# A change to a kernel

A Trainium2 kernel in raw Bass. Each change is traced through the code before it is run; then its result is given, and at the end why.

## The inputs

From the reference program:

~~~python
kernel_name = 'mk_prb_d1_jaxref_r4_2f3741'
_drawn_inputs = setup_inputs
def setup_inputs(seed: int=0):
    np.random.seed(seed)
    _w = jnp.asarray
    def _L0_attn_setup():
        import jax, jax.numpy as jnp
        import numpy as np
        B, N, C, H = (8, 1024, 256, 16)
        D = C // H
        EPS = 1e-12
        def _l2norm(x):
            n = jnp.sqrt(jnp.sum(x * x, axis=-1, keepdims=True))
            return x / jnp.maximum(n, EPS)
        key = jax.random.key(seed)
        ks = jax.random.split(key, 5)
        return {'x': jax.random.normal(ks[0], (B, N, C), dtype=jnp.float32), 'qkv_w': jax.random.normal(ks[1], (C, 3 * C), dtype=jnp.float32) * 0.02, 'qkv_b': jax.random.normal(ks[2], (3 * C,), dtype=jnp.float32) * 0.02, 'proj_w': jax.random.normal(ks[3], (C, C), dtype=jnp.float32) * 0.02, 'proj_b': jax.random.normal(ks[4], (C,), dtype=jnp.float32) * 0.02}
    _L0_attn_in = _L0_attn_setup()
    def _L0_ffn_setup():
        import jax, jax.numpy as jnp
        import numpy as np
        HIDDEN = 256
        INTER = 1024
        key = jax.random.key(seed)
        k1, k2, k3, k4, k5 = jax.random.split(key, 5)
        hidden_states = jax.random.normal(k1, (4, 512, HIDDEN), dtype=jnp.float32)
        W1 = jax.random.normal(k2, (HIDDEN, INTER), dtype=jnp.float32) * (1.0 / np.sqrt(HIDDEN))
        b1 = jax.random.normal(k3, (INTER,), dtype=jnp.float32) * 0.02
        W2 = jax.random.normal(k4, (INTER, HIDDEN), dtype=jnp.float32) * (1.0 / np.sqrt(INTER))
        b2 = jax.random.normal(k5, (HIDDEN,), dtype=jnp.float32) * 0.02
        return {'hidden_states': hidden_states, 'W1': W1, 'b1': b1, 'W2': W2, 'b2': b2}
    _L0_ffn_in = _L0_ffn_setup()
    _d = {'L0_attn_x': _L0_attn_in['x'], 'L0_attn_qkv_w': _L0_attn_in['qkv_w'], 'L0_attn_qkv_b': _L0_attn_in['qkv_b'], 'L0_attn_proj_w': _L0_attn_in['proj_w'], 'L0_attn_proj_b': _L0_attn_in['proj_b'], 'L0_ffn_W1': _L0_ffn_in['W1'], 'L0_ffn_b1': _L0_ffn_in['b1'], 'L0_ffn_W2': _L0_ffn_in['W2'], 'L0_ffn_b2': _L0_ffn_in['b2']}
    _x0 = _d['L0_attn_x']
    _d['L0_attn_x'] = jax.random.normal(jax.random.fold_in(jax.random.key(seed), 1), (8, 1024, 256), dtype=_x0.dtype)
    del _x0
    return _d
def setup_inputs(seed=0):
    import zlib
    import numpy as np
    out = dict(_drawn_inputs(seed))
    spreads = {}
    factors = {'L0_attn_proj_b': 6.418, 'L0_ffn_b1': 8.0, 'L0_ffn_b2': 6.418}
    for name, (base, spread) in spreads.items():
        noise = np.random.default_rng([zlib.crc32(name.encode()), seed]).standard_normal(out[name].shape)
        drawn = base * np.exp(spread * noise) if base else spread * noise
        out[name] = jnp.asarray(drawn.astype(out[name].dtype))
    for name, factor in factors.items():
        out[name] = (out[name] * factor).astype(out[name].dtype)
    return out
~~~

## The kernel

This version passes the check below. Parts that the changes do not touch are left out, as marked.

~~~python
from contextlib import ExitStack
import numpy as np
import concourse.bass as bass
import concourse.mybir as mybir
F32, F32R = mybir.dt.float32, mybir.dt.float32r
ACT = mybir.ActivationFunctionType
ALU = mybir.AluOpType
AXIS = mybir.AxisListType
P = 128
BATCHES, TOKENS, C = 8, 1024, 256
HEADS = 16
D = C // HEADS
INTER = 1024
HALF = TOKENS // 2
TILES = HALF // P
PAIR = 2
PAIRS = TILES // PAIR
KC = C // P
JC = INTER // P
LN_EPS = 1e-5
NORM_EPS = 1e-12
RING = 4
PARTS = JC // 2
AHEAD = 2
BLOCK = 32
GROUPS = P // BLOCK
MOVES = GROUPS * GROUPS
def build(nc, x, qkv_w, qkv_b, proj_w, proj_b, w1, b1, w2, b2, out):
    x_halves = x.rearrange("b (u a p e) c -> (b u) p a (e c)", u=2, a=PAIRS, e=PAIR)
    out_halves = out.rearrange("b (u a p e) c -> (b u) p a (e c)", u=2, a=PAIRS, e=PAIR)
    x_blocked = x.rearrange("b (u f j) (q c) -> (b u) q j f c", u=2, j=BLOCK, q=GROUPS)
    out_blocked = out.rearrange("b (u f j) (q c) -> (b u) q j f c", u=2, j=BLOCK, q=GROUPS)
    ctx = ExitStack()
    with ctx:
        def sb(name, shape, dtype=F32):
            return ctx.enter_context(nc.sbuf_tensor(name, shape, dtype))
        def bank(name):
            return ctx.enter_context(nc.psum_tensor(name, [P, 512], F32))
        def sem(name):
            return ctx.enter_context(nc.semaphore(name))
        w1_hi, w1_lo = (sb(f"w1_{n}", [P, KC, INTER], F32R) for n in ("hi", "lo"))
        w2_hi, w2_lo = (sb(f"w2_{n}", [P, JC, KC, P], F32R) for n in ("hi", "lo"))
        wqk_hi, wqk_lo = (sb(f"wqk_{n}", [P, KC, 2 * C], F32R) for n in ("hi", "lo"))
        wv_hi, wv_lo = (sb(f"wv_{n}", [P, KC, C], F32R) for n in ("hi", "lo"))
        proj_hi, proj_lo = (sb(f"proj_{n}", [P, KC, C], F32R) for n in ("hi", "lo"))
        bias_out = sb("bias_out", [P, C])
        ident = sb("ident", [P, P])
        raise_signs = sb("raise_signs", [P, P])
        head_mask = sb("head_mask", [P, KC, P])
        x_sb = sb("x_sb", [P, 2, TILES, C])
        y_sb = sb("y_sb", [P, 2, TILES, C])
        xn, xn_first = sb("xn", [P, TILES, C]), sb("xn_first", [P, TILES, C])
        xn_hi, xn_lo = (sb(f"xn_{n}", [P, 2, TILES, C], F32R) for n in ("hi", "lo"))
        blocks = sb("blocks", [P, 2, GROUPS, KC, PAIRS, BLOCK, PAIR])
        x_blocks, q_blocks = blocks[:, 0], blocks[:, 1]
        xT_hi, xT_lo = (sb(f"xT_{n}", [P, 2, KC, HALF], F32R) for n in ("hi", "lo"))
        xT_raw = sb("xT_raw", [P, KC, HALF])
        h_hi, h_lo = (sb(f"h_{n}", [P, RING, HALF], F32R) for n in ("hi", "lo"))
        qk_even = sb("qk_even", [P, TILES, 2 * C])
        qk_sq = sb("qk_sq", [P, 2, 2 * C])
        k_hi, k_lo = (sb(f"k_{n}", [P, TILES, C], F32R) for n in ("hi", "lo"))
        qT_hi, qT_lo = (sb(f"qT_{n}", [P, 2, KC, HALF], F32R) for n in ("hi", "lo"))
        g_parts = sb("g_parts", [P, KC, 2, C], F32R)
        g_hi, g_lo = g_parts[:, :, 0, :], g_parts[:, :, 1, :]
        kv = sb("kv", [P, KC, P])
        kv_hi, kv_lo = (sb(f"kv_{n}", [P, KC, P], F32R) for n in ("hi", "lo"))
        m_hi, m_lo = (sb(f"m_{n}", [P, KC, KC, P], F32R) for n in ("hi", "lo"))
        ln_parts = sb("ln_parts", [P, TILES, 6])
        ln_sum, ln_dif, ln_m2, ln_mean = (sb(f"ln_{n}", [P, TILES]) for n in ("sum", "dif", "m2", "mean"))
        ln_v, ln_sd, ln_y0, ln_e, ln_rstd = (sb(f"ln_{n}", [P, TILES]) for n in ("v", "sd", "y0", "e", "rstd"))
        ln_offset = sb("ln_offset", [P, TILES])
        positive = sb("positive", [P, 1])
        qk_v, qk_sd, qk_y0, qk_e, qk_rn = (sb(f"qk_{n}", [P, TILES, 2 * HEADS])
                                           for n in ("v", "sd", "y0", "e", "rn"))
        unread = sb("unread", [P, 1])
        bias_T, bias_T_parts = sb("bias_T", [P, KC]), sb("bias_T_parts", [P, 2, KC])
        y_rows = sb("y_rows", [P, 2, TILES, C])
        w2_raw = sb("w2_raw", [P, JC, C])
        wvp_raw = sb("wvp_raw", [P, 2, KC, C])
        bias_ffn = kv[:].rearrange("p g n -> p (g n)")
        qk_odd = w2_raw[:].rearrange("p j n -> p (j n)").rearrange("p (t n) -> p t n", t=TILES)
        qk = [qk_even[:], qk_odd]
        wqk_raw = qk_even[:, 0:KC, :]
        raise_row = 3 * BLOCK
        raise_rows = qk_sq[0:raise_row + 2].rearrange("p t n -> p (t n)")
        warm = xT_raw[:, 0, 0:P]
        spread_rows = blocks[:].rearrange("p w j k a c b -> p (w j k a c b)")
        qkv_raise, qkv_first = (spread_rows[:, n * 3 * C:(n + 1) * 3 * C] for n in range(2))
        w1_raw = y_sb[:].rearrange("p u t c -> p (u t c)").rearrange("p (k n) -> p k n", k=KC)
        wv_raw, proj_raw = wvp_raw[:, 0], wvp_raw[:, 1]
        q_raw = [y_rows[:, u].rearrange("p t c -> p (t c)").rearrange("p (k n) -> p k n", k=KC) for u in range(2)]
        yT = [xn_first[:].rearrange("p t c -> p (t c)").rearrange("p (k n) -> p k n", k=KC),
              wvp_raw[:].rearrange("p w k n -> p (w k n)").rearrange("p (k n) -> p k n", k=KC)]
        w_bank = [bank(f"w_bank{k}") for k in range(2)]
        v_bank = [bank(f"v_bank{k}") for k in range(2)]
        o_bank = [bank(f"o_bank{k}") for k in range(2)]
        g_bank = bank("g_bank")
        kv_bank = bank("kv_bank")
        first_banks = [o_bank, [g_bank, kv_bank]]
        pair_banks = [o_bank, [g_bank, w_bank[1]]]
        w1_sum = [v_bank[0], kv_bank]
        w1_raise = [None, None, g_bank[:, 2 * P:4 * P], v_bank[1][:, 0:2 * P]]
        kv_raw = kv_bank[:].rearrange("p (g w n) -> p g w n", g=KC, w=2)
        x_loaded = [sem(f"x_loaded{u}") for u in range(2)]
        x_first_loaded = sem("x_first_loaded")
        y_loaded = [sem(f"y_loaded{u}") for u in range(2)]
        w1_loaded = [sem(f"w1_loaded{part}") for part in range(PARTS)]
        w2_loaded = [sem(f"w2_loaded{n}") for n in range(3)]
        wqk_loaded, wvp_loaded = sem("wqk_loaded"), sem("wvp_loaded")
        rows_loaded, bias_o_loaded, bias_T_loaded = sem("rows_loaded"), sem("bias_o_loaded"), sem("bias_T_loaded")
        stored = [sem(f"stored{u}") for u in range(2)]
        const_set = sem("const_set")
        bias_out_ready, bias_T_ready = sem("bias_out_ready"), sem("bias_T_ready")
        w1_raise_ready, qkv_raise_ready = sem("w1_raise_ready"), sem("qkv_raise_ready")
        qkv_rows_loaded = sem("qkv_rows_loaded")
        signs_set, warm_set, raise_rows_cleared = sem("signs_set"), sem("warm_set"), sem("raise_rows_cleared")
        w1_summed, w1_raised, w1_hi_ready, w1_ready = (sem(f"w1_{n}") for n in ("summed", "raised", "hi_ready", "lo_ready"))
        wqk_raised, wqk_hi_ready, wqk_ready = (sem(f"wqk_{n}") for n in ("raised", "hi_ready", "lo_ready"))
        wv_raised = sem("wv_raised")
        w2_hi_ready, w2_ready = sem("w2_hi_ready"), sem("w2_ready")
        wvp_hi_ready, wvp_ready = sem("wvp_hi_ready"), sem("wvp_ready")
        ln_parts_done, ln_sums_done, ln_terms_done = (sem(f"ln_{n}_done") for n in ("parts", "sums", "terms"))
        ln_v_done, ln_sd_done, ln_y0_done, ln_e1_done, ln_e2_done, ln_rstd_done = (
            sem(f"ln_{n}_done") for n in ("v", "sd", "y0", "e1", "e2", "rstd"))
        ln_offset_done, xn_spread = sem("ln_offset_done"), sem("xn_spread")
        xn_done, xn_hi_done, xn_split_done = sem("xn_done"), sem("xn_hi_done"), sem("xn_split_done")
        xn_pair_spread, xn_pair_done = sem("xn_pair_spread"), sem("xn_pair_done")
        xT_pair_ready, xT_pair_hi_done, xT_pair_lo_done = (sem(f"xT_pair_{n}") for n in ("ready", "hi_done", "lo_done"))
        last_y_set = sem("last_y_set")
        x_transposed, x_moved, xT_ready = sem("x_transposed"), sem("x_moved"), sem("xT_ready")
        xT_hi_done, xT_lo_done = sem("xT_hi_done"), sem("xT_lo_done")
        qk_ready, qk_copied, qk_sq_done, qk_ss_done = (sem(f"qk_{n}") for n in ("ready", "copied", "sq_done", "ss_done"))
        qk_v_done, qk_sd_done, qk_y0_done, qk_e1_done, qk_e2_done, qk_rn_done = (
            sem(f"qk_{n}_done") for n in ("v", "sd", "y0", "e1", "e2", "rn"))
        k_done, q_done = sem("k_done"), sem("q_done")
        k_hi_done, k_lo_done = sem("k_hi_done"), sem("k_lo_done")
        g_done = sem("g_done")
        q_transposed, q_moved = sem("q_transposed"), sem("q_moved")
        qT_hi_done, qT_lo_done = sem("qT_hi_done"), sem("qT_lo_done")
        h_ready, h_done, h_lo_done = (sem(n) for n in ("h_ready", "h_done", "h_lo_done"))
        y_ready = sem("y_ready")
        yT_copied, yT_added, yT_spread = (sem(f"yT_{n}") for n in ("copied", "added", "spread"))
        y_done = sem("y_done")
        g_hi_done, g_lo_done, kv_ready = (sem(n) for n in ("g_hi_done", "g_lo_done", "kv_ready"))
        kv_half_done, kv_sum_done, kv_masked, kv_hi_done, kv_done = (
            sem(n) for n in ("kv_half_done", "kv_sum_done", "kv_masked", "kv_hi_done", "kv_done"))
        m_ready, m_hi_done, m_lo_done = sem("m_ready"), sem("m_hi_done"), sem("m_lo_done")
        o_ready, last_o_done = sem("o_ready"), sem("last_o_done")
        def wait(eng, semaphore, count):
            if not (isinstance(count, int) and count <= 0):
                eng.wait_ge(semaphore, count)
        def is_first(s):
            return isinstance(s, int) and s == 0
        def is_second(s):
            return isinstance(s, int) and s == 1
        def is_third(s):
            return isinstance(s, int) and s == 2
        def xn_of(s):
            return xn_first[:] if is_second(s) else y_sb[:, 0] if is_third(s) else xn[:]
        def by_tile(columns):
            return columns.rearrange("f (a p b) -> f a b p", a=PAIRS, b=PAIR)
        def in_pairs(columns):
            return columns.rearrange("f (a b p) -> f a b p", a=PAIRS, b=PAIR)
        def by_pair(tiles):
            return tiles.rearrange("p (a e) c -> p a (e c)", a=PAIRS)
        def by_block(rows):
            return rows.rearrange("p t c -> p (t c)").rearrange("p (f c) -> p f c", c=KC * BLOCK)
        def chunk_columns(j):
            return (slice(None), slice(None), slice(j * P, (j + 1) * P))
        def pair_tokens(a):
            return slice(a * PAIR * P, (a + 1) * PAIR * P)
        def part_columns(part):
            return (slice(None), slice(None), slice(part * 2 * P, (part + 1) * 2 * P))
        def by_chunk(columns):
            return columns.rearrange("p j (m k) -> p j k m", k=KC)
        def part_rows(part):
            return (slice(None), slice(part * 2, (part + 1) * 2))
        def all_batches(eng, opening, half, end, written_out=1):
            opening()
            half(0, 1, 1, False)
            end(0, False)
            with eng.Fori(1, BATCHES - written_out) as b:
                half(b, 2 * b, 0, False)
                half(b, 2 * b + 1, 1, False)
                end(b, False)
            for b in range(BATCHES - written_out, BATCHES):
                half(b, 2 * b, 0, b == BATCHES - 1)
                half(b, 2 * b + 1, 1, b == BATCHES - 1)
                end(b, b == BATCHES - 1)
        block = ctx.enter_context(nc.Block())
        @block.sync
        def _(sp):
            for n, loaded in enumerate((x_first_loaded, x_loaded[0])):
                sp.dma_start(x_sb[:, 0, 2 * n:2 * n + 2, :].rearrange("p e c -> p (e c)"), x_halves[0][:, n]).then_inc(loaded, 16)
            w1_by_chunk = w1.rearrange("(k p) n -> p k n", p=P)
            for part in range(PARTS):
                cols = part_columns(part)
                sp.dma_start(w1_raw[cols], w1_by_chunk[cols]).then_inc(w1_loaded[part], 16)
            w2_by_chunk = w2.rearrange("(j p) n -> p j n", p=P)
            sp.dma_start(w2_raw[:, 0:2], w2_by_chunk[:, 0:2]).then_inc(w2_loaded[0], 16)
            sp.dma_start(wqk_raw, qkv_w[:, 0:2 * C].rearrange("(k p) n -> p k n", p=P)).then_inc(wqk_loaded, 16)
            sp.dma_start(qkv_raise, qkv_b.partition_broadcast(P)).then_inc(qkv_rows_loaded, 16)
            sp.dma_start(qkv_first, qkv_w[0:1, :].rearrange("o n -> (o n)").partition_broadcast(P)).then_inc(qkv_rows_loaded, 16)
            sp.dma_start(w2_raw[:, 2:4], w2_by_chunk[:, 2:4]).then_inc(w2_loaded[1], 16)
            sp.dma_start(by_pair(x_sb[:, 1]), x_halves[1]).then_inc(x_loaded[1], 16)
            sp.dma_start(w2_raw[:, 4:JC], w2_by_chunk[:, 4:JC]).then_inc(w2_loaded[2], 16)
            def load_x(s, u):
                wait(sp, xn_done, s - 1)
                sp.dma_start(by_pair(x_sb[:, u]), x_halves[s]).then_inc(x_loaded[u], 16)
            def load_y(b, u, last):
                wait(sp, stored[u], 16 * GROUPS * b)
                if last and u == 1:
                    sp.dma_start(by_pair(y_sb[:, 1]), x_halves[2 * b + 1]).then_inc(y_loaded[1], 16)
                    return
                for q in range(GROUPS):
                    rows = slice(q * BLOCK, (q + 1) * BLOCK)
                    sp.dma_start(by_block(y_sb[rows, u]), x_blocked[2 * b + u][q]).then_inc(y_loaded[u], 16)
            def store_y(b, u):
                wait(sp, y_done, TILES * (2 * b + u + 1))
                for q in range(GROUPS):
                    rows = slice(q * BLOCK, (q + 1) * BLOCK)
                    sp.dma_start(out_blocked[2 * b + u][q], by_block(y_sb[rows, u])).then_inc(stored[u], 16)
            def move(blocks, to, moved):
                by_row = blocks.rearrange("p j k a c b -> p j (k a) (c b)")
                to_pairs = to.rearrange("f k (a n) -> f (k a) n", a=PAIRS)
                run = BLOCK * PAIR
                for g in range(GROUPS):
                    for j in range(GROUPS):
                        sp.dma_start(to_pairs[j * BLOCK:(j + 1) * BLOCK, :, g * run:(g + 1) * run],
                                     by_row[g * BLOCK:(g + 1) * BLOCK, j]).then_inc(moved, 16)
            def move_q(s, u):
                wait(sp, q_transposed, s + 1)
                if u == 0:
                    wait(sp, y_done, TILES * (s - 1))
                move(q_blocks, q_raw[u], q_moved)
            def move_x(s):
                wait(sp, x_transposed, s - 1)
                move(x_blocks, xT_raw[:], x_moved)
# ... lines 239 to 246 left out
            def opening():
                load_x(4, 0)
                move_x(2)
                move_q(0, 0)
            def half(b, s, u, last):
                move_q(s, u)
                if not last:
                    if not isinstance(b, int) or b < BATCHES - 2:
                        load_x(s + 4, u)
                    move_x(s + 2)
                if u == 0:
                    for stored_half in range(2):
                        store_y(b - 1, stored_half)
                if u == (0 if last else 1):
                    if isinstance(b, int) and b == 0:
                        sp.wait_ge(x_transposed, 1)
                        sp.wait_ge(xn_split_done, 3 * TILES)
                    for loaded_half in range(2):
                        load_y(b, loaded_half, last)
            def end(b, last):
                if not last:
                    return
                rows = out_halves[2 * b + 1]
                sp.wait_ge(last_o_done, 1)
                sp.dma_start(rows[:, 0], y_sb[:, 1, 0:2, :].rearrange("p e c -> p (e c)")).then_inc(stored[1], 16)
                for e in range(PAIR):
                    sp.wait_ge(last_o_done, 2 + e)
                    sp.dma_start(rows[:, 1, e * C:(e + 1) * C], y_sb[:, 1, 2 + e, :]).then_inc(stored[1], 16)
# ... lines 275 to 278 left out
        def _(pool):
            def split_xn(s, u):
                wait(pool, g_done, s - 1)
                wait(pool, xn_hi_done, s + 1)
                for t in range(TILES):
                    if t:
                        wait(pool, xn_split_done, TILES * s + t)
                    nc.gpsimd.tensor_tensor(xn_lo[:, u, t, :], xn_of(s)[:, t, :], xn_hi[:, u, t, :].bitcast(F32),
                                            ALU.subtract).then_inc(xn_split_done, 1)
            def add_last_bias(b):
                pool.wait_ge(y_loaded[1], 16 * (GROUPS * b + 1))
                nc.gpsimd.tensor_tensor(y_sb[:, 1], y_sb[:, 1],
                                        bias_out[:].unsqueeze(1).to_broadcast([P, TILES, C]),
                                        ALU.add).then_inc(last_y_set, 1)
            def add_rows(b, u):
                wait(pool, y_loaded[u], 16 * GROUPS * (b + 1))
                wait(pool, yT_spread, KC * (2 * b + u + 1))
                for t in range(TILES):
                    if t:
                        wait(pool, y_done, TILES * (2 * b + u) + t)
                    nc.gpsimd.tensor_tensor(y_sb[:, u, t, :], y_sb[:, u, t, :], y_rows[:, u, t, :],
                                            ALU.add).then_inc(y_done, 1)
            def w2_low(part):
                rows = part_rows(part)
                pool.wait_ge(w2_hi_ready, part + 1)
                nc.gpsimd.tensor_tensor(w2_lo[rows], by_chunk(w2_raw[rows]), w2_hi[rows].bitcast(F32),
                                        ALU.subtract).then_inc(w2_ready, 1)
            def less_first(cols):
                nc.gpsimd.tensor_tensor(qkv_raise[:, cols], qkv_raise[:, cols], qkv_first[:, cols],
                                        ALU.subtract).then_inc(qkv_raise_ready, 1)
# ... lines 309 to 331 left out
            def opening():
# ... lines 333 to 343 left out
                pool.wait_ge(bias_T_loaded, 32)
                nc.gpsimd.tensor_tensor(bias_T[:], bias_T_parts[:, 0, :], bias_T_parts[:, 1, :], ALU.add).then_inc(bias_T_ready, 1)
                pool.wait_ge(q_done, 1)
                split_xn(1, 1)
                pool.wait_ge(bias_o_loaded, 32)
                nc.gpsimd.tensor_tensor(bias_out[:], bias_out[:], bias_ffn, ALU.add).then_inc(bias_out_ready, 1)
                pool.wait_ge(k_lo_done, 2)
                split_xn(2, 0)
# ... lines 352 to 361 left out
            def half(b, s, u, last):
                if not last:
                    split_xn(s + 2, u)
                elif u == 0:
                    pool.wait_ge(bias_out_ready, 1)
                    add_last_bias(b)
            def end(b, last):
                if not last:
                    add_rows(b, 0)
                    add_rows(b, 1)
            all_batches(pool, opening, half, end)
        @block.scalar
        def _(act):
            def copy(to, what):
                return nc.scalar.activation(to, what, ACT.Copy)
            def ln_sqrt(s):
                wait(act, ln_v_done, s + 1)
                nc.scalar.activation(ln_sd[:], ln_v[:], ACT.Sqrt).then_inc(ln_sd_done, 1)
            def normalise(s, u):
                wait(act, ln_offset_done, s)
                if is_third(s):
                    act.wait_ge(w1_ready, JC)
                elif isinstance(s, int) and s == 3:
                    act.wait_ge(xT_ready, KC)
                    act.wait_ge(xn_split_done, TILES)
# ... lines 387 to 390 left out
                for t in range(TILES):
                    done = nc.scalar.activation(to[:, t, :], x_sb[:, u, t, :], ACT.Identity,
                                                bias=ln_offset[:, t:t + 1], scale=ln_rstd[:, t:t + 1])
                done.then_inc(xn_spread, 1)
                wait(act, xn_spread, s + 1)
                nc.scalar.activation(to[:, :, 0:1], to[:, :, 0:1], ACT.Identity, bias=1.0).then_inc(xn_done, 1)
            def xn_high(s, u):
                wait(act, xn_done, s + 1)
                wait(act, g_done, s - 1)
                copy(xn_hi[:, u], xn_of(s)).then_inc(xn_hi_done, 1)
            def xT_high_pair(a, k):
                if a == 0:
                    act.wait_ge(xT_pair_ready, k + 1)
                else:
                    act.wait_ge(xT_ready, k + 1)
                copy(xT_hi[:, 0, k, pair_tokens(a)], pair_banks[a][k][:, 0:PAIR * P]).then_inc(
                    xT_pair_hi_done if a == 0 else xT_hi_done, 1)
            def xT_high_first(s, u, k):
                wait(act, xT_ready, KC * s + k + 1)
                copy(xT_hi[:, u, k, :], first_banks[u][k][:]).then_inc(xT_hi_done, 1)
            def xT_high(s, u):
                wait(act, x_moved, 16 * MOVES * (s - 1))
                for k in range(KC):
                    copy(in_pairs(xT_hi[:, u, k, :]), by_tile(xT_raw[:, k, :])).then_inc(xT_hi_done, 1)
# ... lines 415 to 426 left out
            def qk_sqrt(s):
                wait(act, qk_v_done, s + 1)
                nc.scalar.activation(qk_sd[:], qk_v[:], ACT.Sqrt).then_inc(qk_sd_done, 1)
            def k_high(s, u):
                wait(act, k_done, s + 1)
                wait(act, g_done, s)
                copy(k_hi[:], qk[u][:, :, C:2 * C]).then_inc(k_hi_done, 1)
            def h_high(s, j):
                wait(act, h_ready, JC * s + j + 1)
                nc.scalar.activation(h_hi[:, j % RING, :], w_bank[j % 2][:], ACT.Relu).then_inc(h_done, 1)
            def qT_high(s, u):
                wait(act, q_moved, 16 * MOVES * (s + 1))
                for k in range(KC):
                    copy(in_pairs(qT_hi[:, u, k, :]), by_tile(q_raw[u][:, k, :])).then_inc(qT_hi_done, 1)
            def yT_out(b, u, k):
                if u == 0:
                    wait(act, y_ready, KC * b + k + 1)
                else:
                    wait(act, o_ready, 2 * KC * b + KC + k + 1)
                wait(act, yT_spread, KC * (2 * b + u - 2) + k + 1)
                nc.scalar.activation(by_tile(yT[u][:, k, :]), in_pairs(o_bank[k][:]), ACT.Identity,
                                     bias=bias_T[:, k:k + 1]).then_inc(yT_copied, 1)
            def g_high(b):
                wait(act, g_done, 2 * b + 2)
                copy(g_hi, g_bank[:].rearrange("p (k n) -> p k n", k=KC)).then_inc(g_hi_done, 1)
            def m_high(b):
                wait(act, m_ready, b + 1)
                copy(m_hi[:], by_chunk(g_bank[:].rearrange("p (g n) -> p g n", g=KC))).then_inc(m_hi_done, 1)
            def w1_high(part):
                cols = part_columns(part)
                if part < 2:
                    act.wait_ge(w1_summed, part + 1)
                    raised_part = w1_sum[part][:].rearrange("p (k n) -> p k n", k=KC)
                else:
                    act.wait_ge(w1_raised, part - 1)
                    raised_part = w1_raw[cols]
                copy(w1_hi[cols], raised_part).then_inc(w1_hi_ready, 1)
            def w2_high(part):
                rows = part_rows(part)
                act.wait_ge(w2_loaded[min(part, 2)], 16)
                copy(w2_hi[rows], by_chunk(w2_raw[rows])).then_inc(w2_hi_ready, 1)
# ... lines 468 to 481 left out
                h_high(0, 1)
                w2_high(1)
                h_high(0, 2)
                w1_high(2)
                w1_high(3)
                act.wait_ge(wqk_raised, 1)
                copy(wqk_hi[:], wqk_raw).then_inc(wqk_hi_ready, 1)
                h_high(0, 3)
                h_high(0, 4)
                ln_sqrt(1)
                qk_out(0, 0, 0)
                normalise(1, 1)
                qk_out(0, 0, 1)
                w2_high(2)
                w2_high(3)
                xn_high(0, 0)
                ln_sqrt(2)
                h_high(0, 5)
                xT_high_first(1, 1, 0)
                xT_high_first(1, 1, 1)
                qk_out(0, 0, 2)
                qk_out(0, 0, 3)
                normalise(2, 0)
                h_high(0, 6)
                qk_sqrt(0)
                h_high(0, 7)
                qk_out(1, 1, 0)
                k_high(0, 0)
                qk_out(1, 1, 1)
                h_high(1, 0)
                qk_out(1, 1, 2)
                xn_high(1, 1)
                h_high(1, 1)
                act.wait_ge(bias_T_ready, 1)
                act.wait_ge(xn_split_done, 2 * TILES)
                yT_out(0, 0, 0)
                yT_out(0, 0, 1)
                qk_out(1, 1, 3)
                xT_high(2, 0)
                qk_sqrt(1)
                h_high(1, 2)
            def half(b, s, u, last):
                ahead = not (last and u == 1)
                if not is_second(s):
                    h_high(s, 2)
                k_high(s, u)
                if is_second(s):
                    xn_high(2, 0)
                h_high(s, 3)
                if ahead:
                    qk_out(s + 1, 1 - u, 0)
                h_high(s, 4)
                if is_second(s):
                    g_high(b)
                if not last:
                    ln_sqrt(s + 2)
                    normalise(s + 2, u)
                if u == 1 and not is_second(s):
                    g_high(b)
                if not last:
                    xn_high(s + 2, u)
                h_high(s, 5)
                if ahead:
                    qk_out(s + 1, 1 - u, 1)
                h_high(s, 6)
                if is_second(s):
                    qT_high(0, 0)
                if ahead:
                    if not is_second(s):
                        qT_high(s, u)
                    qk_out(s + 1, 1 - u, 2)
                if not ahead:
                    m_high(b)
                h_high(s, 7)
                if ahead:
                    qk_out(s + 1, 1 - u, 3)
                    h_high(s + 1, 0)
                    qk_sqrt(s + 1)
                if is_second(s):
                    qT_high(s, u)
                if u == 1 and ahead:
                    m_high(b)
                if ahead:
                    h_high(s + 1, 1)
                    if u == 0:
                        yT_out(b, 0, 0)
                        yT_out(b, 0, 1)
                else:
                    qT_high(s, u)
                if not last and not is_second(s):
                    xT_high(s + 2, u)
            def end(b, last):
                if isinstance(b, int) and b == 0:
                    act.wait_ge(wvp_ready, 2)
                if not last:
                    yT_out(b, 1, 0)
                    yT_out(b, 1, 1)
                    if isinstance(b, int) and b == 0:
                        xT_high(3, 1)
                    return
                act.wait_ge(y_done, TILES * 2 * b + 1)
                for q in range(GROUPS):
                    rows = slice(q * BLOCK, (q + 1) * BLOCK)
                    act.dma_start(out_blocked[2 * b][q], by_block(y_sb[rows, 0])).then_inc(stored[0], 16)
            all_batches(act, opening, half, end)
        @block.vector
        def _(dve):
            def less(to, whole, high):
                return nc.vector.tensor_tensor(to, whole, high.bitcast(F32), ALU.subtract)
            def rsqrt(s, v, sd, y0, e, to, sd_done, y0_done, e1_done, e2_done, to_done):
                wait(dve, sd_done, s + 1)
                nc.vector.reciprocal(y0, sd).then_inc(y0_done, 1)
                wait(dve, y0_done, s + 1)
                nc.vector.tensor_tensor(e, v, y0, ALU.mult).then_inc(e1_done, 1)
                wait(dve, e1_done, s + 1)
                nc.vector.scalar_tensor_tensor(e, e, -0.5, y0, ALU.mult, ALU.mult).then_inc(e2_done, 1)
                wait(dve, e2_done, s + 1)
                nc.vector.scalar_tensor_tensor(to, e, 1.5, y0, ALU.add, ALU.mult).then_inc(to_done, 1)
                wait(dve, to_done, s + 1)
            def variance(s, b, u):
                row_stats(s, b, u)
                moments(s)
            def row_stats(s, b, u):
                first = is_first(s)
                if first:
                    wait(dve, x_first_loaded, 16)
                else:
                    wait(dve, x_loaded[u], 16 * (b + 1))
                for t in range(TILES):
                    if first and t == TILES // 2:
                        wait(dve, x_loaded[0], 16)
                    done = nc.vector.bn_stats(ln_parts[:, t, :], x_sb[:, u, t, :])
                done.then_inc(ln_parts_done, 1)
            def moments(s):
                wait(dve, ln_parts_done, s + 1)
                even, odd = ln_parts[:, :, 0:3], ln_parts[:, :, 3:6]
                nc.vector.tensor_tensor(ln_sum[:], even[:, :, 1], odd[:, :, 1], ALU.add)
                nc.vector.tensor_tensor(ln_dif[:], even[:, :, 1], odd[:, :, 1], ALU.subtract)
                nc.vector.tensor_tensor(ln_m2[:], even[:, :, 2], odd[:, :, 2], ALU.add).then_inc(ln_sums_done, 1)
                wait(dve, ln_sums_done, s + 1)
                nc.vector.tensor_scalar(ln_mean[:], ln_sum[:], 0.5, None, ALU.mult)
                nc.vector.tensor_scalar(ln_m2[:], ln_m2[:], 1.0 / C, LN_EPS, ALU.mult, ALU.add)
                nc.vector.scalar_tensor_tensor(ln_dif[:], ln_dif[:], 0.25, ln_dif[:], ALU.mult,
                                               ALU.mult).then_inc(ln_terms_done, 1)
                wait(dve, ln_terms_done, s + 1)
                nc.vector.tensor_tensor(ln_v[:], ln_m2[:], ln_dif[:], ALU.add).then_inc(ln_v_done, 1)
                wait(dve, ln_v_done, s + 1)
            def spread(s):
                wait(dve, xn_done, s)
                rsqrt(s, ln_v[:], ln_sd[:], ln_y0[:], ln_e[:], ln_rstd[:],
                      ln_sd_done, ln_y0_done, ln_e1_done, ln_e2_done, ln_rstd_done)
                nc.vector.scalar_tensor_tensor(ln_offset[:], ln_mean[:], -1.0, ln_rstd[:], ALU.mult,
                                               ALU.mult).then_inc(ln_offset_done, 1)
            def normalise_first():
                rsqrt(0, ln_v[:], ln_sd[:], ln_y0[:], ln_e[:], ln_rstd[:],
                      ln_sd_done, ln_y0_done, ln_e1_done, ln_e2_done, ln_rstd_done)
                for a in range(PAIRS):
                    for t in range(a * PAIR, (a + 1) * PAIR):
                        done = nc.vector.tensor_scalar(xn[:, t, :], x_sb[:, 0, t, :], ln_mean[:, t:t + 1],
                                                       ln_rstd[:, t:t + 1], ALU.subtract, ALU.mult)
                    spread_done, raised_done = (xn_pair_spread, xn_pair_done) if a == 0 else (xn_spread, xn_done)
                    done.then_inc(spread_done, 1)
                    dve.wait_ge(spread_done, 1)
                    first = xn[:, a * PAIR:(a + 1) * PAIR, 0:1]
                    nc.vector.tensor_scalar(first, first, 1.0, None, ALU.add).then_inc(raised_done, 1)
            def raised(weights, by):
                return nc.vector.tensor_tensor(weights, weights, by.unsqueeze(1).to_broadcast(list(weights.shape)), ALU.add)
            def raise_w1(part):
                dve.wait_ge(w1_raise_ready, part - 1)
                dve.wait_ge(w1_loaded[part], 16)
                raised(w1_raw[part_columns(part)], w1_raise[part]).then_inc(w1_raised, 1)
            def w1_low(part):
                cols = part_columns(part)
                dve.wait_ge(w1_hi_ready, part + 1)
                less(w1_lo[cols], w1_raw[cols], w1_hi[cols]).then_inc(w1_ready, 2)
            def w1_low_chunk(j):
                cols = chunk_columns(j)
                dve.wait_ge(w1_hi_ready, j // 2 + 1)
                raised_part = w1_sum[j // 2][:].rearrange("p (k n) -> p k n", k=KC)
                less(w1_lo[cols], raised_part[chunk_columns(j % 2)], w1_hi[cols]).then_inc(w1_ready, 1)
            def transpose_blocks(to, token_major, done):
                for a in range(PAIRS):
                    pair = token_major[:, a * PAIR:(a + 1) * PAIR, :].rearrange("p b (k j c) -> p b k j c", k=KC, c=BLOCK)
                    last = nc.vector.transpose(to[:, :, :, a].rearrange("p j k c b -> p b k j c"), pair)
                last.then_inc(done, 1)
            def transpose_x(s):
                wait(dve, xn_done, s + 1)
                wait(dve, x_moved, 16 * MOVES * (s - 2))
                transpose_blocks(x_blocks, xn_of(s), x_transposed)
            def transpose_q(s, u):
                wait(dve, q_done, s + 1)
                wait(dve, q_moved, 16 * MOVES * s)
                transpose_blocks(q_blocks, qk[u][:, :, 0:C], q_transposed)
            def xT_low_pair(a, k):
                dve.wait_ge(xT_pair_hi_done if a == 0 else xT_hi_done, k + 1)
                to, high = (t[:, 0, k, pair_tokens(a)] for t in (xT_lo, xT_hi))
                less(to, pair_banks[a][k][:, 0:PAIR * P], high).then_inc(xT_pair_lo_done if a == 0 else xT_lo_done, 1)
            def xT_low_first(s, u, k):
                wait(dve, xT_hi_done, KC * s + k + 1)
                less(xT_lo[:, u, k, :], first_banks[u][k][:], xT_hi[:, u, k, :]).then_inc(xT_lo_done, 1)
            def xT_low(s, u):
                for k in range(KC):
                    wait(dve, xT_hi_done, KC * s + k + 1)
                    less(in_pairs(xT_lo[:, u, k, :]), by_tile(xT_raw[:, k, :]), in_pairs(xT_hi[:, u, k, :])).then_inc(xT_lo_done, 1)
            def sum_squares(s, t):
                wait(dve, qk_sq_done, TILES * s + t + 1)
                nc.vector.tensor_reduce(qk_v[:, t, :], qk_sq[:, t % 2, :].rearrange("p (h d) -> p h d", d=D),
                                        AXIS.X, ALU.add).then_inc(qk_ss_done, 1)
            def bound(s):
                wait(dve, qk_ss_done, TILES * (s + 1))
                nc.vector.tensor_scalar(qk_v[:], qk_v[:], NORM_EPS * NORM_EPS, None, ALU.max).then_inc(qk_v_done, 1)
            def norms(s):
                wait(dve, qk_v_done, s + 1)
                rsqrt(s, qk_v[:], qk_sd[:], qk_y0[:], qk_e[:], qk_rn[:],
                      qk_sd_done, qk_y0_done, qk_e1_done, qk_e2_done, qk_rn_done)
                wait(dve, qk_copied, TILES * (s + 1))
            def divide(n, u, done):
                part = qk[u][:, :, n * C:(n + 1) * C].rearrange("p t (h d) -> p t h d", d=D)
                by = qk_rn[:, :, n * HEADS:(n + 1) * HEADS].unsqueeze(3).to_broadcast([P, TILES, HEADS, D])
                nc.vector.tensor_tensor(part, part, by, ALU.mult).then_inc(done, 1)
            def k_low(s, u):
                wait(dve, k_hi_done, s + 1)
                less(k_lo[:], qk[u][:, :, C:2 * C], k_hi[:]).then_inc(k_lo_done, 1)
            def qT_low(s, u):
                wait(dve, qT_hi_done, KC * (s + 1))
                to, high = (t[:, u].rearrange("f k (a b p) -> f (k a) b p", a=PAIRS, b=PAIR) for t in (qT_lo, qT_hi))
                less(to, q_raw[u].rearrange("f k (a p b) -> f (k a) b p", a=PAIRS, b=PAIR), high).then_inc(qT_lo_done, 1)
            def h_low(s, j):
                r = j % RING
                wait(dve, h_done, JC * s + j + 1)
                nc.vector.scalar_tensor_tensor(h_lo[:, r, :], w_bank[j % 2][:], 0.0, h_hi[:, r, :].bitcast(F32),
                                               ALU.max, ALU.subtract).then_inc(h_lo_done, 1)
            def g_low(b):
                wait(dve, g_hi_done, b + 1)
                less(g_lo, g_bank[:].rearrange("p (k n) -> p k n", k=KC), g_hi).then_inc(g_lo_done, 1)
            def mask_kv(b):
                wait(dve, kv_ready, b + 1)
                nc.vector.tensor_copy(kv[:], kv_raw[:, :, 0, :]).then_inc(kv_half_done, 1)
                wait(dve, kv_half_done, b + 1)
                nc.vector.tensor_tensor(kv[:], kv_raw[:, :, 1, :], kv[:], ALU.add).then_inc(kv_sum_done, 1)
                wait(dve, kv_sum_done, b + 1)
                nc.vector.tensor_tensor(kv[:], kv[:], head_mask[:], ALU.mult).then_inc(kv_masked, 1)
                wait(dve, kv_masked, b + 1)
                nc.vector.tensor_copy(kv_hi[:], kv[:]).then_inc(kv_hi_done, 1)
                wait(dve, kv_hi_done, b + 1)
                less(kv_lo[:], kv[:], kv_hi[:]).then_inc(kv_done, 1)
            def m_low(b):
                wait(dve, m_hi_done, b + 1)
                less(m_lo[:], by_chunk(g_bank[:].rearrange("p (g n) -> p g n", g=KC)), m_hi[:]).then_inc(m_lo_done, 1)
            def add_attention(b, k, last):
                wait(dve, o_ready, (2 * b * KC) + k + 1)
                wait(dve, yT_copied, KC * 2 * b + k + 1)
                to = by_tile(yT[0][:, k, :])
                nc.vector.tensor_tensor(to, in_pairs((w_bank if last else v_bank)[k][:]), to, ALU.add).then_inc(yT_added, 1)
            def spread_y(b, u, k):
                if u == 0:
                    wait(dve, yT_added, KC * b + k + 1)
                else:
                    wait(dve, yT_copied, KC * (2 * b + 1) + k + 1)
                if k == 0:
                    wait(dve, y_done, TILES * (2 * b + u - 1))
                rows = y_rows[:, u].rearrange("p t c -> p (t c)").rearrange("p (f c k) -> p k f c", c=BLOCK, k=KC)
                nc.vector.transpose(rows[:, k], yT[u][:, k, :].rearrange("p (f j) -> p f j", j=BLOCK)).then_inc(yT_spread, 1)
            def add_rows(b):
                dve.wait_ge(y_loaded[0], 16 * GROUPS * (b + 1))
                dve.wait_ge(yT_spread, KC * (2 * b + 1))
                nc.vector.tensor_tensor(y_sb[:, 0], y_sb[:, 0], y_rows[:, 0], ALU.add).then_inc(y_done, 1)
            def add_last(b):
                dve.wait_ge(last_y_set, 1)
                for n, (begin, stop, bank_of) in enumerate(((0, 2, o_bank[0]), (2, 3, o_bank[1]), (3, 4, v_bank[0]))):
                    dve.wait_ge(o_ready, 2 * KC * b + KC + n + 1)
                    tiles = y_sb[:, 1, begin:stop, :].rearrange("p t (m k) -> p t m k", k=KC)
                    by_channel = bank_of[:, 0:(stop - begin) * C].rearrange("p (t k m) -> p t m k", k=KC, m=P)
                    nc.vector.tensor_tensor(tiles, by_channel, tiles, ALU.add).then_inc(last_o_done, 1)
            nc.vector.memset(warm, 0.0).then_inc(warm_set, 1)
            nc.vector.memset(raise_rows[0:raise_row], 0.0).then_inc(raise_rows_cleared, 1)
            variance(0, 0, 0)
            normalise_first()
            xT_low_pair(0, 0)
            xT_low_pair(0, 1)
            w1_low_chunk(0)
            xT_low_pair(1, 0)
            xT_low_pair(1, 1)
            w1_low_chunk(1)
            h_low(0, 0)
            w1_low_chunk(2)
            w1_low_chunk(3)
# ... lines 769 to 817 left out
            def half(b, s, u, last):
# ... lines 819 to 846 left out
                if ahead:
                    sum_squares(s + 1, 1)
                else:
                    mask_kv(b)
                h_low(s, 6)
# ... lines 852 to 871 left out
                if ahead:
                    h_low(s + 1, 1)
                    divide(1, 1 - u, k_done)
                else:
                    qT_low(s, u)
            def end(b, last):
                if last:
                    for k in range(KC):
                        add_attention(b, k, last)
                        spread_y(b, 0, k)
                else:
                    for k in range(KC):
                        add_attention(b, k, last)
# ... lines 885 to 894 left out
        def _(pe):
            def product(to, left, right, first=True, last=True, shared=False):
                nc.tensor.matmul(to, left[0], right[0], start=first, stop=False, skip_group_check=shared)
                nc.tensor.matmul(to, left[0], right[1], start=False, stop=False, skip_group_check=shared)
                return nc.tensor.matmul(to, left[1], right[0], start=False, stop=last, skip_group_check=shared)
            def tile(t):
                return slice(t * P, (t + 1) * P)
            def raise_by(to, first):
                return nc.tensor.matmul(to, raise_signs[0:raise_row + 2], raise_rows[:, first:first + to.shape[1]], start=True, stop=True)
            def part_of_sum(part, k):
                return w1_sum[part][:, k * 2 * P:(k + 1) * 2 * P]
            def spread_part(part):
                first = part * 2 * P
                for k in range(KC):
                    nc.tensor.matmul(part_of_sum(part, k), raise_signs[0:raise_row + 2], raise_rows[:, first:first + 2 * P],
                                     start=k == 0, stop=False, skip_group_check=True)
            def raise_part(part):
                first = part * 2 * P
                pe.wait_ge(w1_loaded[part], 16)
                for k in range(KC):
                    done = nc.tensor.matmul(part_of_sum(part, k), ident[:], w1_raw[:, k, first:first + 2 * P],
                                            start=False, stop=k == KC - 1, skip_group_check=True)
                done.then_inc(w1_summed, 1)
            def transpose_pair(a):
                pe.wait_ge(xn_pair_done if a == 0 else xn_done, 1)
                for k in range(KC):
                    for e in range(PAIR):
                        done = nc.tensor.transpose(pair_banks[a][k][:, tile(e)], xn[:, a * PAIR + e, k * P:(k + 1) * P],
                                                   ident[:])
                    done.then_inc(xT_pair_ready if a == 0 else xT_ready, 1)
            def transpose_x(s, u):
                wait(pe, xn_done, s + 1)
                for k in range(KC):
                    for t in range(TILES):
                        done = nc.tensor.transpose(first_banks[u][k][:, tile(t)], xn_of(s)[:, t, k * P:(k + 1) * P],
                                                   ident[:])
                    done.then_inc(xT_ready, 1)
# ... lines 932 to 945 left out
            def ffn_up(s, u, j):
                if is_first(s):
                    wait(pe, w1_ready, j + 1)
                wait(pe, h_lo_done, JC * s + j - 1)
                for k in range(KC):
                    done = product(w_bank[j % 2][:],
                                   (w1_hi[:, k, tile(j)], w1_lo[:, k, tile(j)]),
                                   (xT_hi[:, u, k, :], xT_lo[:, u, k, :]), k == 0, k == KC - 1)
                done.then_inc(h_ready, 1)
            def ffn_up_first():
                def part(k, a, weights, of, first=False, last=False):
                    return nc.tensor.matmul(w_bank[0][:, pair_tokens(a)], weights[:, k, tile(0)], of[:, 0, k, pair_tokens(a)],
                                            start=first, stop=last, skip_group_check=True)
# ... lines 959 to 976 left out
            def chunks(columns):
                return columns.rearrange("p k m -> p (k m)")
# ... lines 979 to 993 left out
            def ffn_down_last(s, batch, j):
                r = j % RING
                if j == 0:
                    wait(pe, qk_copied, TILES * (s + 1))
                for t in range(TILES):
                    if j == 0 and t % 2 == 0:
                        wait(pe, yT_copied, KC * 2 * batch + 1 + t // 2)
                    apart = t == TILES - 1
                    to = v_bank[0][:, 0:C] if apart else o_bank[t // 2][:, (t % 2) * C:(t % 2 + 1) * C]
                    product(to, (h_hi[:, r, tile(t)], h_lo[:, r, tile(t)]),
                            (chunks(w2_hi[:, j]), chunks(w2_lo[:, j])), j == 0 and (apart or t % 2 == 0), False, shared=True)
# ... lines 1005 to 1028 left out
            def project(b):
                wait(pe, kv_done, b + 1)
                for g in range(KC):
                    done = product(g_bank[:, g * C:(g + 1) * C], (kv_hi[:, g, :], kv_lo[:, g, :]),
                                   (proj_hi[:, g, :], proj_lo[:, g, :]))
                done.then_inc(m_ready, 1)
            def attend(b, u, banks):
                wait(pe, m_lo_done, b + 1)
                wait(pe, qT_lo_done, 2 * b + u + 1)
                for k in range(KC):
                    for g in range(KC):
                        done = product(banks[k][:], (m_hi[:, g, k, :], m_lo[:, g, k, :]),
                                       (qT_hi[:, u, g, :], qT_lo[:, u, g, :]), g == 0 and u == 0, g == KC - 1,
                                       shared=u == 1)
                    done.then_inc(o_ready, 1)
            def attend_last(b):
                wait(pe, qT_lo_done, 2 * b + 2)
                for t in range(TILES):
                    to = v_bank[0][:, 0:C] if t == TILES - 1 else o_bank[t // 2][:, (t % 2) * C:(t % 2 + 1) * C]
                    for g in range(KC):
                        done = product(to, (qT_hi[:, 1, g, tile(t)], qT_lo[:, 1, g, tile(t)]),
                                       (chunks(m_hi[:, g]), chunks(m_lo[:, g])), False, g == KC - 1, shared=True)
                    if t:
                        done.then_inc(o_ready, 1)
            def keep_warm(count):
                for _ in range(count):
                    nc.tensor.matmul(w_bank[0][:, 0:P], warm, warm, start=True, stop=True)
# ... lines 1056 to 1071 left out
            def opening():
                for j in range(JC):
                    if j + AHEAD < JC:
                        ffn_up(0, 0, j + AHEAD)
                    else:
                        ffn_up(1, 1, j + AHEAD - JC)
                    ffn_down(0, 0, 0, j)
# ... lines 1079 to 1093 left out
            def half(b, s, u, last):
                ahead = not (last and u == 1)
                for j in range(JC):
# ... lines 1097 to 1112 left out
                    if j == 5 and ahead:
                        query_key(s + 1, 1 - u, 3, b)
                    if j == (4 if ahead else 3) and u == 1:
                        if isinstance(b, int) and b == 0:
                            pe.wait_ge(wvp_ready, 2)
                        key_value(b)
                    if j == (6 if ahead else 4) and u == 1:
                        project(b)
            def end(b, last):
                if last:
                    attend_last(b)
                    return
                wait(pe, qk_copied, TILES * (2 * b + 3))
                attend(b, 0, v_bank)
                attend(b, 1, o_bank)
            all_batches(pe, opening, half, end)
INPUTS = {"L0_attn_x": "x", "L0_attn_qkv_w": "qkv_w", "L0_attn_qkv_b": "qkv_b", "L0_attn_proj_w": "proj_w",
          "L0_attn_proj_b": "proj_b", "L0_ffn_W1": "w1", "L0_ffn_b1": "b1", "L0_ffn_W2": "w2", "L0_ffn_b2": "b2"}
def kernel(**inputs):
    import concourse.bacc as bacc
    from concourse.bass_utils import run_bass_kernel_spmd
    nc = bacc.Bacc("TRN2", target_bir_lowering=False, num_devices=1)
    arrays, tensors = {}, {}
    for name, short in INPUTS.items():
        arrays[short] = np.ascontiguousarray(inputs[name])
        tensors[short] = nc.dram_tensor(short, arrays[short].shape, mybir.dt.from_np(arrays[short].dtype),
                                        kind="ExternalInput").ap()
    tensors["out"] = nc.dram_tensor("out", arrays["x"].shape, F32, kind="ExternalOutput").ap()
    build(nc, **tensors)
    return run_bass_kernel_spmd(nc, [arrays], core_ids=[0]).results[0]["out"]
~~~

## The check

Each version is built for the chip and then run in the instruction-level simulator with its race detector on. The run must end, and the outputs must be finite and agree with the reference within bounds. A version can fail by a data race, a semaphore race, a deadlock, NaN or inf, wrong values, a read of memory that it has not written, or a refusal by the build. The simulator fills memory that was never written with NaN and refuses most reads of bytes that still belong to an earlier tile.

## Change 1, to the kernel above

~~~diff
--- before.py
+++ after.py
@@ -66,7 +66,9 @@
         kv_hi, kv_lo = (sb(f"kv_{n}", [P, KC, P], F32R) for n in ("hi", "lo"))
         m_hi, m_lo = (sb(f"m_{n}", [P, KC, KC, P], F32R) for n in ("hi", "lo"))
         ln_parts = sb("ln_parts", [P, TILES, 6])
-        ln_sum, ln_dif, ln_m2, ln_mean = (sb(f"ln_{n}", [P, TILES]) for n in ("sum", "dif", "m2", "mean"))
+        ln_sum, ln_dif, ln_m2 = (sb(f"ln_{n}", [P, TILES]) for n in ("sum", "dif", "m2"))
+        ln_moments = sb("ln_moments", [P, TILES, 2])
+        ln_mean = ln_moments[:, :, 0]
         ln_v, ln_sd, ln_y0, ln_e, ln_rstd = (sb(f"ln_{n}", [P, TILES]) for n in ("v", "sd", "y0", "e", "rstd"))
         ln_offset = sb("ln_offset", [P, TILES])
         positive = sb("positive", [P, 1])
@@ -614,12 +616,22 @@
                 done.then_inc(ln_parts_done, 1)
             def moments(s):
                 wait(dve, ln_parts_done, s + 1)
+                if isinstance(s, int):
+                    for t in range(TILES):
+                        done = nc.vector.bn_aggr(ln_moments[:, t, :], ln_parts[:, t, :])
+                        if t >= TILES - 2:
+                            done.then_inc(ln_terms_done if t < TILES - 1 else ln_sums_done, 1)
+                    wait(dve, ln_terms_done, s + 1)
+                    wait(dve, ln_sums_done, s + 1)
+                    nc.vector.tensor_scalar(ln_v[:], ln_moments[:, :, 1], LN_EPS, None, ALU.add).then_inc(ln_v_done, 1)
+                    wait(dve, ln_v_done, s + 1)
+                    return
                 even, odd = ln_parts[:, :, 0:3], ln_parts[:, :, 3:6]
                 nc.vector.tensor_tensor(ln_sum[:], even[:, :, 1], odd[:, :, 1], ALU.add)
                 nc.vector.tensor_tensor(ln_dif[:], even[:, :, 1], odd[:, :, 1], ALU.subtract)
                 nc.vector.tensor_tensor(ln_m2[:], even[:, :, 2], odd[:, :, 2], ALU.add).then_inc(ln_sums_done, 1)
                 wait(dve, ln_sums_done, s + 1)
-                nc.vector.tensor_scalar(ln_mean[:], ln_sum[:], 0.5, None, ALU.mult)
+                nc.vector.tensor_scalar(ln_mean, ln_sum[:], 0.5, None, ALU.mult)
                 nc.vector.tensor_scalar(ln_m2[:], ln_m2[:], 1.0 / C, LN_EPS, ALU.mult, ALU.add)
                 nc.vector.scalar_tensor_tensor(ln_dif[:], ln_dif[:], 0.25, ln_dif[:], ALU.mult,
                                                ALU.mult).then_inc(ln_terms_done, 1)
@@ -630,7 +642,7 @@
                 wait(dve, xn_done, s)
                 rsqrt(s, ln_v[:], ln_sd[:], ln_y0[:], ln_e[:], ln_rstd[:],
                       ln_sd_done, ln_y0_done, ln_e1_done, ln_e2_done, ln_rstd_done)
-                nc.vector.scalar_tensor_tensor(ln_offset[:], ln_mean[:], -1.0, ln_rstd[:], ALU.mult,
+                nc.vector.scalar_tensor_tensor(ln_offset[:], ln_mean, -1.0, ln_rstd[:], ALU.mult,
                                                ALU.mult).then_inc(ln_offset_done, 1)
             def normalise_first():
                 rsqrt(0, ln_v[:], ln_sd[:], ln_y0[:], ln_e[:], ln_rstd[:],
~~~

### Trace

1. The diff, hunk by hunk.
 - Allocation: `ln_mean` stops being its own `[P, TILES]` tensor. `ln_moments` `[P, TILES, 2]` is added, and `ln_mean = ln_moments[:, :, 0]` is a view of step 2.
 - `moments`, integer `s`: four `bn_aggr` calls write `ln_moments[:, t, :]` from `ln_parts[:, t, :]`. The one for t=2 increments `ln_terms_done`, the one for t=3 `ln_sums_done`. After two waits, one `tensor_scalar` writes `ln_v` and increments `ln_v_done`; then the function returns.
 - `moments`, loop `s`: the old arithmetic stays, with `ln_mean` as its output view.
 - `spread`: `ln_mean[:]` becomes `ln_mean`.

2. Space. In bytes per partition, the large tensors are:
 - weights w1 16384, w2 16384, wqk 8192, wv 4096, proj 4096;
 - bias_out, ident, raise_signs, head_mask 3072;
 - x_sb and y_sb 16384, xn and xn_first 8192, xn_hi/lo 16384, blocks 8192;
 - xT_hi/lo 16384, xT_raw 4096, h 16384, qk_even 8192, qk_sq 4096, k 8192, qT 16384;
 - g_parts 4096, kv 1024, kv_hi/lo 2048, m 4096, the five `qk_*` 2560;
 - y_rows 8192, w2_raw 8192, wvp_raw 4096.

 These total 209408. The small ones were ln_parts 96, ten `[P, TILES]` tensors 160, positive and unread 8, bias_T and its parts 24: 288. The change takes 16 away and adds 32, so 209712. The Trainium skill's SBUF page gives about 208 KiB usable, which is 212992. About 3280 bytes remain, and the build has room.

3. Values. Does `bn_aggr` give what the old lines gave? The old code reads `ln_parts` as two triples: `even = ln_parts[:, :, 0:3]`, `odd = ln_parts[:, :, 3:6]`, with index 1 the mean and index 2 a sum of squared deviations, since it is scaled by `1.0 / C`. Its variance is (m2_even + m2_odd)/256 + 0.25·(mean_even − mean_odd)². With 128 elements in each triple that is the population variance of the merged groups, and 0.5·sum is the merged mean. Aggregating the six numbers of one tile into (mean, variance) is the same quantity. The new `ln_v` then adds `LN_EPS` once, as `ln_m2` did. Input is `[P, 6]`, output `[P, 2]`, both fp32 in SBUF on VectorE and both starting at partition 0. The values agree to rounding.

4. Writers before readers under the view. At s=0, `variance(0, 0, 0)` runs `row_stats`, then `moments(0)`. The four calls fill `ln_moments[:, 0..3, :]`, all 8 words. `normalise_first` reads `ln_mean[:, t:t + 1]`, a `[P, 1]` scalar at word 2t, which holds the mean of tile t. Word 2t+1 holds the variance, read only by the `ln_v` line. In the loop branch only the even words are written; `ln_v` there comes from `ln_m2` and `ln_dif`, so the stale odd words are never used. `ln_sum`, `ln_dif` and `ln_m2` are first written in that branch before being read there, so skipping them at integer `s` leaves no unwritten read.

5. Can the `ln_v` instruction read an unfinished `bn_aggr` result? Calls t=0 and t=1 carry no increment. The skill's PSUM page calls the VectorE queue strict FIFO and says engine-attached increments fire on completion; its Vector page says the next op starts only after the pipe has emptied, and that a semaphore removes the stale same-engine read. t=3 is the last of the four, and `wait(dve, ln_sums_done, s + 1)` is on its increment. When that wait passes, t=0, 1 and 2 have finished as well; t=2 also has its own wait on `ln_terms_done`. The data dependence is held.

6. Semaphore counts. At s=0: `ln_terms_done` goes 0→1 at t=2, `ln_sums_done` 0→1 at t=3, and both waits ask for 1. At s=1 both reach 2. In the loop branch at s=6, say, `ln_sums_done` reaches 7 through the `ln_m2` line and is awaited at 7; `ln_terms_done` reaches 7 through the `ln_dif` line and is awaited at 7. At s=15, both reach 16. Each branch contributes exactly one increment to each, so mixed branches cannot shift a count. Could the wait on `ln_terms_done` be met by a different increment? Only DVE increments it, once per `s`, and DVE waits for that value before the next call. `ln_v_done` also rises once per `s` in either branch, which is what ACT's `ln_sqrt` awaits. No deadlock and no ambiguous wait arises.

7. Overwriting `ln_mean` early. The old code wrote it after the `ln_sums_done` wait; now the first `bn_aggr` comes straight after the `ln_parts_done` wait. Who may still be reading? For s=0 the readers are the four `tensor_scalar` of `normalise_first`; DVE then waits `dve.wait_ge(spread_done, 1)` for each pair, so they are finished before `moments(1)`. For later `s` the reader is the `ln_offset` line of `spread(s)`, also on DVE. ACT's printed `normalise` lines take `ln_offset` and `ln_rstd`, never `ln_mean`. Where `row_stats` follows `spread`, the parts wait also covers that read. The exact order in the opening and in `half` is left out. The stale case the skill warns of is a read after a write. No cross-engine reader exists in the printed lines.

8. Input side. `bn_aggr` reads `ln_parts` after `wait(dve, ln_parts_done, s + 1)`, the increment on the fourth `bn_stats`, last in FIFO order. A following `row_stats` overwrites `ln_parts` only after the waits on the aggregate results, because `moments` does not return before `ln_v_done`. `ln_v` against ACT: `ln_sqrt(s-1)` read it, and `spread(s-1)` waits `ln_sd_done` in `rsqrt` before it can finish on DVE; the position of that write is unchanged.

9. Operands. `tensor_scalar(..., LN_EPS, None, ALU.add)` has the form already used for `first`. Its input is a step-2 fp32 view, legal as a free-dimension step. `scalar_tensor_tensor` with `ln_mean` has `[P, TILES]` on all tensors. `ln_mean[:, t:t + 1]` slices the view to `[P, 1]`.

10. Forecast: a pass. The riskiest new access is the `ln_v` read of all four variances when only the last two writers carry increments; `wait(dve, ln_sums_done, s + 1)` closes it. What remains uncertain is the builder's view of `bn_aggr` on a `[P, 6]` input and the left-out DVE order.

Verdict before the run: it passes the check (chance of passing: 88 in 100).

### Result

The version passed the check. It also gave the right result on a Trainium2 chip.

## Why change 1 passed

A near version deadlocked:

~~~text
DeadlockException: Deadlock detected!
simulate(): machine quiescent with 32 timeline(s) still parked — deadlock:
  core 0 I-1591: parked on SemWait { wait: SyncWait { sync_type: semaphore, id: 142, ant_name: Some("ln_terms_done"), wait_mode: sem_ge_reg, wait_value: None, wait_reg: Some("DVE_tmp_1580") }, receive_overhead_ns: 7 }
  core 0 I-2597: parked on SemWait { wait: SyncWait { sync_type: semaphore, id: 186, ant_name: Some("h_lo_done"), wait_mode: sem_ge_reg, wait_value: None, wait_reg: Some("PE_tmp_2594") }, receive_overhead_ns: 29 }
[cut]
~~~

From that version to this one:

~~~diff
--- before.py
+++ after.py
@@ -620,5 +620,7 @@
                     for t in range(TILES):
                         done = nc.vector.bn_aggr(ln_moments[:, t, :], ln_parts[:, t, :])
-                    done.then_inc(ln_sums_done, 1)
+                        if t >= TILES - 2:
+                            done.then_inc(ln_terms_done if t < TILES - 1 else ln_sums_done, 1)
+                    wait(dve, ln_terms_done, s + 1)
                     wait(dve, ln_sums_done, s + 1)
                     nc.vector.tensor_scalar(ln_v[:], ln_moments[:, :, 1], LN_EPS, None, ALU.add).then_inc(ln_v_done, 1)
~~~

The change splits `moments(s)` into two branches that share semaphores. Python-integer `s` takes the `bn_aggr` branch; the `Fori` trips keep the old arithmetic, which waits `wait(dve, ln_sums_done, s + 1)` and then `wait(dve, ln_terms_done, s + 1)`. Those waits are absolute, so every earlier `s` must have added one to both semaphores.

The line that keeps this right is `done.then_inc(ln_terms_done if t < TILES - 1 else ln_sums_done, 1)` under `if t >= TILES - 2`: t=2 adds one to `ln_terms_done`, t=3 one to `ln_sums_done`.

The near version had only `done.then_inc(ln_sums_done, 1)`. Its integer trips left `ln_terms_done` behind, and the first loop trip then waited for a count that its own single increment could not reach. The message fits: I-1591 is parked on `ln_terms_done` with a register-held value (`DVE_tmp_1580`), so in the loop branch. The `h_lo_done` wait with `PE_tmp_2594` is likely a consequence, since DVE's `h_low` supplies that semaphore.

The `ln_v` read of all four variances is held by `wait(dve, ln_sums_done, s + 1)`: its increment is on the last `bn_aggr` of a strict-FIFO engine.

The trace in hindsight. The forecast was right. Step 6 decided it: "Each branch contributes exactly one increment to each, so mixed branches cannot shift a count". That is what the near version broke, although step 10 ranked the `ln_v` read as riskier. Recounted, the large tensors give 209408 bytes, the small ones 288, and 209712 after the change, leaving about 3,000 of about 208 KiB; the counts 1, 2, 7 and 16 also hold. Step 5 reports the pipe-emptying statement without the page's qualification that a next op which is not held starts earlier; the waits and the FIFO order carry steps 5 and 7. Which branch `s` = 15 takes (step 6) rests on left-out lines; its count of 16 holds in either branch. Step 7 rested on the left-out order in the opening and `half`. The result settles that order for the simulator, and the builder's acceptance of `bn_aggr` on a `[P, 6]` input; the chip's right result is reported separately.

To carry over. When a Python-time branch replaces part of a routine that a runtime loop also uses with absolute semaphore counts, check that each branch adds the same amount to every semaphore the other branch waits on.
